# Four-layer conditioned transformer with attention, MLPs and one mixture-of-experts layer

A Trainium2 kernel in raw Bass, and a series of changes to it. Each change is traced through the code, then its result is given.

The kernel runs four layers over two sequences of 512 rows and 144 channels, as ten jobs in which the post-attention work of one phase overlaps the attention of another. Sync loads inputs and weights by DMA. Tensor does transposes and matmuls into PSUM banks such as `MISC`, `D0` and `D1`, scalar does the exponentials, tanh and modulation, vector does the norms, maxima and residuals, and gpsimd does the inverse square roots of the row norms and copies. Contractions over 144 channels are split into 128 rows and a `_tail` operand, whose row `ONE` carries the bias, if any, against a row of ones. Every order between engines comes from explicit semaphores: `Steps` gives the count to wait for per job and tile, and `misc_free` guards the shared `MISC` bank.

## The inputs

The reference program's inputs, by name, type and shape:

~~~text
x: float32 [2, 512, 144]
cond_1152: float32 [2, 144]
L0_cond_W_qkv: float32 [144, 432]
L0_cond_b_qkv: float32 [432]
L0_cond_W_proj: float32 [144, 144]
L0_cond_b_proj: float32 [144]
L0_cond_W_fc1: float32 [144, 576]
L0_cond_b_fc1: float32 [576]
L0_cond_W_fc2: float32 [576, 144]
L0_cond_b_fc2: float32 [144]
L0_cond_W_ada: float32 [144, 864]
L0_cond_b_ada: float32 [864]
L1_cond_g1: float32 [1]
L1_cond_g2: float32 [1]
L1_cond_qkv_w: float32 [432, 144]
L1_cond_qkv_b: float32 [432]
L1_cond_qg: float32 [1]
L1_cond_kg: float32 [1]
L1_cond_proj_w: float32 [144, 144]
L1_cond_proj_b: float32 [144]
L1_cond_fc1_w: float32 [576, 144]
L1_cond_fc1_b: float32 [576]
L1_cond_fc2_w: float32 [144, 576]
L1_cond_fc2_b: float32 [144]
L1_cond_ada_w: float32 [864, 144]
L1_cond_ada_b: float32 [864]
L2_cond_w_adaln: float32 [144, 864]
L2_cond_b_adaln: float32 [864]
L2_cond_w_qkv: float32 [144, 432]
L2_cond_b_qkv: float32 [432]
L2_cond_w_proj: float32 [144, 144]
L2_cond_b_proj: float32 [144]
L2_cond_w_gate: float32 [144, 4]
L2_cond_w1: float32 [4, 144, 576]
L2_cond_b1: float32 [4, 576]
L2_cond_w2: float32 [4, 576, 144]
L2_cond_b2: float32 [4, 144]
L3_cond_w_mod: float32 [144, 864]
L3_cond_b_mod: float32 [864]
L3_cond_w_qkv: float32 [144, 432]
L3_cond_b_qkv: float32 [432]
L3_cond_g_q: float32 [9]
L3_cond_g_k: float32 [9]
L3_cond_w_proj: float32 [144, 144]
L3_cond_b_proj: float32 [144]
L3_cond_w1: float32 [144, 576]
L3_cond_b1: float32 [576]
L3_cond_w2: float32 [576, 144]
L3_cond_b2: float32 [144]
~~~

## The kernel

This version passes the check below. Parts that the changes do not touch are left out, as marked.

~~~python
import math
from contextlib import ExitStack
import concourse.bass as bass
from concourse import mybir
ALU = mybir.AluOpType
ACT = mybir.ActivationFunctionType
AX = mybir.AxisListType
F32 = mybir.dt.float32
BF16 = mybir.dt.bfloat16
I32 = mybir.dt.int32
P = 128
B, L, C = 2, 512, 144
H, HD = 16, 9
TAIL = C - P
ONE = TAIL
FF = 4 * C
FC = -(-FF // P)
FR = FF - (FC - 1) * P
NT = L // P
NK = L // P
G = 4
NG = H // G
NE = 4
SPLIT = 3
BLOCK = 32
MROW = SPLIT * BLOCK
KW = (SPLIT - 1) * HD + BLOCK
OC = 32
STEPS = G * NK
LAYERS = 4
PHASES = LAYERS * B
JOBS = PHASES + 2
LN_EPS = 1e-6
TINY = 1e-24
GELU_CUBE = 0.044715
GELU_SCALE = (2 / math.pi) ** 0.5
FAR = 32.0
ROOT_GUESS = float(0x5F3759DF)
NORMED = (1, 3)
SHIFT1, SCALE1, SHIFT2, SCALE2 = range(4)
ADA = {SHIFT1: 0, SCALE1: 1, SHIFT2: 3, SCALE2: 4}
GATES = (2, 5)
def has_post(j):
    return j >= 2
def has_pre(j):
    return j < PHASES
def post_layer(j):
    return (j - 2) // 2
def pre_layer(j):
    return j // 2
def is_moe(j):
    return has_post(j) and post_layer(j) == 2
def normed(j):
    return has_pre(j) and pre_layer(j) in NORMED
def start_of(job, j, t):
    return j == job and isinstance(t, int) and t == 0
def experts(j):
    return (NE if is_moe(j) else 1) if has_post(j) else 0
class Steps:
    def __init__(self, sem, per):
        self.sem, self.per = sem, per
    def upto(self, j, t, k):
        return sum(NT * int(self.per(i)) for i in range(j)) + t * int(self.per(j)) + k
class Count:
    def __init__(self):
        self.base, self.n = 0, 0
    def loop(self, i, first, per):
        self.start, self.per = self.base + self.n, per
        self.base, self.n = self.start + (i - first) * per, 0
    def end_loop(self, count):
        assert self.n == self.per, f"counts in the loop's body: {self.n}"
        self.base, self.n = self.start + count * self.per, 0
    def value(self):
        return self.base + self.n
class Chain(Count):
    def __init__(self, eng, sem):
        super().__init__()
        self.eng, self.sem = eng, sem
    def __call__(self, ins):
        self.n += 1
        ins.then_inc(self.sem, 1)
        self.eng.wait_ge(self.sem, self.value())
def build(nc, a, out):
    with ExitStack() as ctx:
        def sb(name, shape, dt=F32):
            return ctx.enter_context(nc.sbuf_tensor(name, shape, dt))
        def sem(name):
            return ctx.enter_context(nc.semaphore(name))
        ps = ctx.enter_context(nc.psum_tensor("ps", [P, 8, 512], F32))
# ... lines 90 to 92 left out
        X = sb("X", [P, B * NT * C])
# ... lines 94 to 159 left out
        W = [wset[0], wset[1], wset[2], wset[0]]
# ... lines 161 to 163 left out
        W[2]["w2"] = big[:, 2 * NE * FF:].rearrange("p (e c n) -> p e c n", e=NE, c=FC)
        w_gate = sb("w_gate", [P, NE])
        w_gate_tail = sb("w_gate_tail", [P, NE])
        ada = big[:, 0:LAYERS * 6 * C].rearrange("p (l n) -> p l n", l=LAYERS)
        assert LAYERS * 6 * C <= 2 * NE * FF
        ada_tail = probs[:].rearrange("p k g q -> p (k g q)")[:, 0:LAYERS * 6 * C].rearrange(
            "p (l n) -> p l n", l=LAYERS)
# ... lines 171 to 176 left out
        raw_ada = raw2[:, 13 * C:20 * C].rearrange("p (r n) -> p r n", r=7)
        x_in = sem("x_in")
        c_in = sem("c_in")
        small_in = sem("small_in")
        ada_in = sem("ada_in")
        raw_in = sem("raw_in")
        w_in = [sem(f"w{n}_in") for n in range(LAYERS)]
        out_stored = sem("out_stored")
        ident_made = sem("ident_made")
        rows_cleared = sem("rows_cleared")
        presets = sem("presets")
        pool_presets = sem("pool_presets")
        half_ready = sem("half_ready")
        silu_exp = sem("silu_exp")
        tail_set = sem("tail_set")
        silu_ready = sem("silu_ready")
        turn_psum = sem("turn_psum")
        turn_sbuf = sem("turn_sbuf")
        mods_psum = sem("mods_psum")
        mods_ready = sem("mods_ready")
        gates_psum = sem("gates_psum")
        gates_ready = sem("gates_ready")
        weights_scaled = sem("weights_scaled")
# ... lines 200 to 211 left out
        def unit(p, u):
            return p * NG + u
# ... lines 214 to 267 left out
        def rows_of(rows, j, t, g):
            n = (j % B) * H + g * G
            return rows[0:MROW].rearrange("p (n l) -> p n l", l=L)[:, n:n + G, bass.ds(t * P, P)]
        hidden = ps[:].rearrange("p n f -> p (n f)")[:, D0 * 512 + 3 * P:(D1 + 1) * 512]
        flat_bend = bend[:].rearrange("p c q -> p (c q)")
        def group_of(m, p, u):
            n = (p % B) * NT
            return m[:].rearrange("p (t h d) -> p t h d", t=B * NT, d=HD)[:, n:n + NT, bass.ds(u * G, G), :]
        @block.sync
        def _(sp):
            n_small = [0]
            def rows(dst, src, s):
                sp.dma_start(dst, src).then_inc(s, 16)
            sp.dma_start(X[:].rearrange("p (t c) -> p t c", c=C),
                         a["x"].rearrange("b (t p) c -> p (b t) c", p=P)).then_inc(x_in, 16)
            cond = a["cond_1152"].rearrange("b c -> c b")
            sp.dma_start(cT[:], cond[0:P], allow_slow_non_contiguous=True).then_inc(c_in, 16)
            sp.dma_start(cT_tail[0:TAIL, :], cond[P:C], allow_slow_non_contiguous=True).then_inc(c_in, 16)
            ada_w = {0: "L0_cond_W_ada", 2: "L2_cond_w_adaln", 3: "L3_cond_w_mod"}
            ada_b = ["L0_cond_b_ada", "L1_cond_ada_b", "L2_cond_b_adaln", "L3_cond_b_mod"]
# ... lines 288 to 298 left out
            def flat(name):
                return a[name].rearrange("(o n) -> o n", o=1)
            def load(l, qkv, bqkv, proj, bproj, w1=None, b1=None, w2=None, b2=None):
                w, s = W[l], w_in[l]
                rows(w["qkv"][:], a[qkv][0:P], s)
                rows(w["qkv_tail"][0:TAIL], a[qkv][P:C], s)
                rows(w["qkv_tail"][ONE:ONE + 1], flat(bqkv), s)
                rows(w["proj"][:], a[proj][0:P], s)
                rows(w["proj_tail"][0:TAIL], a[proj][P:C], s)
                rows(w["proj_tail"][ONE:ONE + 1], flat(bproj), s)
                if w1:
                    rows(w["w1"][:, 0], a[w1][0:P], s)
                    rows(w["w1_tail"][0:TAIL, 0], a[w1][P:C], s)
                    rows(w["w1_tail"][ONE:ONE + 1, 0], flat(b1), s)
                    rows(w["w2"][:, 0, 0:FC - 1], a[w2][0:(FC - 1) * P].rearrange("(c p) n -> p c n", p=P), s)
                    rows(w["w2"][0:FR, 0, FC - 1], a[w2][(FC - 1) * P:FF], s)
                    rows(w["w2"][FR:FR + 1, 0, FC - 1], flat(b2), s)
            sp.wait_ge(rows_cleared, 1)
            load(0, *["L0_cond_" + n for n in ("W_qkv", "b_qkv", "W_proj", "b_proj",
                                               "W_fc1", "b_fc1", "W_fc2", "b_fc2")])
            w = W[1]
            rows(raw_qkv[:, 0:3], a["L1_cond_qkv_w"][0:3 * P].rearrange("(r p) n -> p r n", p=P), raw_in)
            rows(raw_qkv[0:3 * C - 3 * P, 3], a["L1_cond_qkv_w"][3 * P:3 * C], raw_in)
            rows(raw_proj[:, 0], a["L1_cond_proj_w"][0:P], raw_in)
            rows(raw_proj[0:TAIL, 1], a["L1_cond_proj_w"][P:C], raw_in)
            rows(raw_fc1[:, 0:4], a["L1_cond_fc1_w"][0:4 * P].rearrange("(r p) n -> p r n", p=P), raw_in)
            rows(raw_fc1[0:FR, 4], a["L1_cond_fc1_w"][4 * P:FF], raw_in)
            rows(raw_fc2[:, 0], a["L1_cond_fc2_w"][0:P], raw_in)
            rows(raw_fc2[0:TAIL, 1], a["L1_cond_fc2_w"][P:C], raw_in)
            rows(w["qkv_tail"][ONE:ONE + 1], flat("L1_cond_qkv_b"), w_in[1])
            rows(w["proj_tail"][ONE:ONE + 1], flat("L1_cond_proj_b"), w_in[1])
            rows(w["w1_tail"][ONE:ONE + 1, 0], flat("L1_cond_fc1_b"), w_in[1])
            rows(w["w2"][FR:FR + 1, 0, FC - 1], flat("L1_cond_fc2_b"), w_in[1])
            load(2, *["L2_cond_" + n for n in ("w_qkv", "b_qkv", "w_proj", "b_proj")])
            rows(w_gate[:], a["L2_cond_w_gate"][0:P], w_in[2])
            rows(w_gate_tail[0:TAIL], a["L2_cond_w_gate"][P:C], w_in[2])
            sp.wait_ge(mods_psum, 1)
            sp.wait_ge(gates_psum, len(gate_list))
            sp.wait_ge(rows_cleared, 2)
            w = W[2]
            w1, b1 = a["L2_cond_w1"], a["L2_cond_b1"]
            w2, b2 = a["L2_cond_w2"], a["L2_cond_b2"]
            rows(w["w1"], w1[:, 0:P].rearrange("e p n -> p e n"), w_in[2])
            rows(w["w1_tail"][0:TAIL], w1[:, P:C].rearrange("e p n -> p e n"), w_in[2])
            rows(w["w1_tail"][ONE:ONE + 1], b1.rearrange("(o e) n -> o e n", o=1), w_in[2])
            for e in range(NE):
                rows(w["w2"][:, e, 0:FC - 1], w2[e, 0:(FC - 1) * P].rearrange("(c p) n -> p c n", p=P), w_in[2])
            rows(w["w2"][0:FR, :, FC - 1], w2[:, (FC - 1) * P:FF].rearrange("e p n -> p e n"), w_in[2])
            rows(w["w2"][FR:FR + 1, :, FC - 1], b2.rearrange("(o e) n -> o e n", o=1), w_in[2])
            sp.wait_ge(mlp_psum.sem, mlp_psum.upto(3, NT, 0))
            load(3, *["L3_cond_" + n for n in ("w_qkv", "b_qkv", "w_proj", "b_proj", "w1", "b1", "w2", "b2")])
            y = out.rearrange("b (t p) c -> p (b t) c", p=P)
            for j in (PHASES, PHASES + 1):
                for t in range(NT):
                    sp.wait_ge(x_stored.sem, x_stored.upto(j, t, 1))
                    n = (j % B) * NT + t
                    sp.dma_start(y[:, n], X[:, n * C:(n + 1) * C]).then_inc(out_stored, 16)
            sp.wait_ge(out_stored, 16 * B * NT)
        SCALED = (1, 2, 3, 4)
        W_LOADS = [16 * 12, 16 * 4, 16 * (6 + 2 + 3 + NE + 2), 16 * 12]
        RAW_LOADS = 16 * 10
        ADA_LOADS = 16 * (2 * 3 + LAYERS)
        def misc_uses(j, A, M, N, D, R):
            return A + (G - 1) * M + N + D * experts(j) + 2 * NG * R
        def attended(p):
            n = 1
            for i in range(-1, p + 1):
                R = has_pre(i + 1)
# ... lines 367 to 371 left out
        def slots(eng, slot, count=None, per=None):
            def loop(p, last, parts):
                with eng.Fori(1, last + 1) as s:
                    if count:
                        count.loop(s, 1, per(p + 1, *parts))
                    slot(p, p + 1, s, *parts)
                if count:
                    count.end_loop(last)
# ... lines 380 to 382 left out
            for p in range(PHASES):
                R = has_pre(p + 1)
# ... lines 385 to 392 left out
        ROWS = (6, 7, 8, 9, 10, 11, 12, 13)
        VALUES, TURN = 1, 3
        TURNOVER_ROWS = (6, 7, 9, 11, 13, 15, 17, 19)
        TURNOVER_MAX = 8
        def fc1_at(e):
            return FC1 + e * FC2
        def added_at(j):
            return fc1_at(experts(j)) if has_post(j) else 1
        def length(j, s, M, D, R):
            n = STEPS + (TURNOVER_MAX if is_turnover(s) else 0)
            if not M and is_turnover(s):
                n = TURN + 1
            return max(n, added_at(j) + 2 if D else 0)
        def is_turnover(s):
            return isinstance(s, int) and s == NG
        def of_maxima(p, s):
            return (p + 1, 0, TURNOVER_MAX) if is_turnover(s) else (p, s + 1, 0)
        def rows_at(n, s):
            table = TURNOVER_ROWS if is_turnover(s) else ROWS
            return table.index(n) if n in table else None
        @block.tensor
        def _(pe):
            pe.wait_ge(ident_made, 1)
            pe.wait_ge(raw_in, RAW_LOADS)
            for n, (src, dst) in enumerate(turns):
# ... lines 418 to 420 left out
                pe.transpose(ps[0:m, n % 8, 0:k], src, ident[0:k, 0:k]).then_inc(turn_psum, 1)
            pe.wait_ge(turn_sbuf, len(turns))
            pe.wait_ge(ada_in, ADA_LOADS)
            pe.wait_ge(silu_ready, 2)
            for l in range(LAYERS):
                for i in range(4):
# ... lines 427 to 431 left out
                    last = pe.matmul(ps[0:TAIL, 1, o:o + B], ada_tail[0:ONE + 1, l, c0 + P:c0 + C],
                                     sT_tail[0:ONE + 1, :], start=False, stop=True)
            last.then_inc(mods_psum, 1)
            for n, (l, g, b) in enumerate(gate_list):
                if n >= 6:
# ... lines 437 to 439 left out
                pe.matmul(ps[:, bank, 0:C], sB_tail[0:ONE + 1, b], ada_tail[0:ONE + 1, l, c0:c0 + C],
                          start=False, stop=True).then_inc(gates_psum, 1)
            pe.wait_ge(mods_ready, 1)
            pe.wait_ge(gates_ready, len(gate_list))
            pe.wait_ge(presets, 1)
            pe.wait_ge(pool_presets, 1)
            misc = Count()
            def use_misc():
                pe.wait_ge(misc_free, misc.value() + 1)
                misc.n += 1
            def score_keys(p, u, n, rows_stored):
                kt, h = divmod(n, G)
                if kt == 0 and h == G - 1:
                    pe.wait_ge(misc_free, rows_stored + 2)
                pe.wait_ge(exp_done, unit(p, u) * STEPS + n + 1)
                head = ((p % B) * H + u * G + h) * L
                pe.matmul(ps[:, KEYB + n % 2], k_rows[:, bass.ds(head + kt * P, P)],
                          q_rows[:, bass.ds(head, L)], start=True, stop=True).then_inc(key_scores, 1)
            def score_queries(p, u, n):
                h, qt = divmod(n, NT)
                pe.wait_ge(max_taken, unit(p, u) * STEPS + n + 1)
                head = ((p % B) * H + u * G + h) * L
                pe.matmul(ps[:, MAXB + n % 2], q_rows[0:MROW, bass.ds(head + qt * P, P)],
                          k_rows[0:MROW, bass.ds(head, L)], start=True, stop=True).then_inc(max_scores, 1)
            def turn_max(p, s, h):
                pe.wait_ge(max_split, unit(p, s) * G + h + 1)
                use_misc()
                for qt in range(NT):
                    last = pe.matmul(ps[MROW:MROW + 2, MISC, qt * P:(qt + 1) * P], mx_parts[:, h, qt, :],
                                     identb[:], start=True, stop=True)
                last.then_inc(max_rows, 1)
            def values(p, u, kt):
                pe.wait_ge(exp_done, unit(p, u) * STEPS + (kt + 1) * G + 2)
# ... lines 473 to 478 left out
                if kt == NK - 1:
                    last.then_inc(pv_done, 1)
            def turn_attn(p, u):
                pe.wait_ge(attn_t_ready, unit(p, u) + 2)
                use_misc()
                for qt in range(NT):
                    last = pe.transpose(ps[:, MISC, qt * P:(qt + 1) * P], attn_t[:, qt * P:(qt + 1) * P], ident[:])
                last.then_inc(attn_psum, 1)
            def turn_x(j, t, k):
                pe.wait_ge(x_normed.sem, x_normed.upto(j, t, k))
                pe.transpose(ps[:, D0, 0:P], xn[:, 0:P], ident[:])
                pe.transpose(ps[0:TAIL, D0, P:2 * P], xn[:, P:C], ident[:]).then_inc(xT_psum.sem, 1)
            def post(n, j, t):
                l = post_layer(j)
                if n == O:
                    pe.wait_ge(hT_ready.sem, hT_ready.upto(j, t, 0))
                    if not start_of(2, j, t):
                        pe.wait_ge(hid_ready.sem, hid_ready.upto(j, t, 0))
                    pe.wait_ge(o_staged.sem, o_staged.upto(j, t, 1))
                    pe.transpose(ps[:, D0, 0:P], o_tile[:, 0:P], ident[:])
                    pe.transpose(ps[0:TAIL, D0, P:2 * P], o_tile[:, P:C], ident[:]).then_inc(oT_psum.sem, 1)
                if n == PROJ:
                    if isinstance(t, int) and t == 0 and j % 2 == 0:
                        pe.wait_ge(w_in[l], W_LOADS[l])
                        pe.wait_ge(weights_scaled, SCALED[l])
                    pe.wait_ge(oT_ready.sem, oT_ready.upto(j, t, 1))
                    w = W[l]
                    pe.matmul(ps[:, D0, 0:C], oT[:], w["proj"][:], start=True, stop=False)
                    pe.matmul(ps[:, D0, 0:C], oT_tail[:], w["proj_tail"][:],
                              start=False, stop=True).then_inc(proj_psum.sem, 1)
                if n == X1:
                    turn_x(j, t, 1)
                if n == FC1:
                    pe.wait_ge(hT_ready.sem, hT_ready.upto(j, t, 1))
                    pe.wait_ge(parts_ready.sem, parts_ready.upto(j, t, 0))
                    if is_moe(j):
                        pe.matmul(ps[:, D0, 0:NE], hT[:], w_gate[:], start=True, stop=False)
                        pe.matmul(ps[:, D0, 0:NE], hT_tail[:], w_gate_tail[:],
                                  start=False, stop=True).then_inc(logits_psum.sem, 1)
                        pe.wait_ge(logits_read.sem, logits_read.upto(j, t, 1))
                for e in range(experts(j) + 1):
                    if n == fc1_at(e):
                        if e:
                            pe.wait_ge(hid_ready.sem, hid_ready.upto(j, t, e))
                        if e < experts(j):
                            fc1(j, t, e)
                        if e:
                            fc2(j, t, e - 1)
            def pre(n, j, t):
# ... lines 528 to 530 left out
                if n == QKV:
                    if isinstance(t, int) and t == 0 and j % 2 == 0:
                        pe.wait_ge(w_in[l], W_LOADS[l])
                        pe.wait_ge(weights_scaled, SCALED[l])
                    pe.wait_ge(hT_ready.sem, hT_ready.upto(j, t, 1 + has_post(j)))
                    if not has_post(j) and not start_of(0, j, t):
                        pe.wait_ge(parts_ready.sem, parts_ready.upto(j, t, 0))
                    w = W[l]
                    pe.matmul(ps[:, D1, 0:3 * C], hT[:], w["qkv"][:], start=True, stop=False)
                    pe.matmul(ps[:, D1, 0:3 * C], hT_tail[:], w["qkv_tail"][:],
                              start=False, stop=True).then_inc(qkv_psum.sem, 1)
            def turn_rows(j, t, i):
                if i == 0:
                    pe.wait_ge(parts_ready.sem, parts_ready.upto(j, t, 1))
                use_misc()
                g, parts, step = i // 2, k_parts if i % 2 else q_parts, HD if i % 2 else 0
                for h in range(G):
                    for r in range(SPLIT):
                        last = pe.matmul(ps[r * BLOCK:(r + 1) * BLOCK, MISC, h * P:(h + 1) * P],
                                         parts[:, g * G + h, r * step:r * step + BLOCK], identb[:],
                                         start=True, stop=True)
                last.then_inc(rows_psum.sem, 1)
            def fc1(j, t, e):
                w = W[post_layer(j)]
                for c in range(FC):
                    m = min(P, FF - c * P)
                    o = ps[0:m, D1, c * P:(c + 1) * P] if c < FC - 1 else ps[0:m, D0, 3 * P:4 * P]
                    pe.matmul(o, w["w1"][:, e, c * P:c * P + m], hT[:], start=True, stop=False)
                    last = pe.matmul(o, w["w1_tail"][:, e, c * P:c * P + m], hT_tail[:],
                                     start=False, stop=True)
                last.then_inc(hid_psum.sem, 1)
            def fc2(j, t, e):
                w = W[post_layer(j)]
                use_misc()
                for c in range(FC):
                    last = pe.matmul(ps[:, MISC, 0:C], hid[:, (c + 1) % FC, :], w["w2"][:, e, c, :],
                                     start=(c == 0), stop=(c == FC - 1))
                last.then_inc(mlp_psum.sem, 1)
            def slot(p, j, s, A, M, N, D, R):
                rows_stored = misc.value()
                mp, mg, m0 = of_maxima(p, s)
                for n in range(length(j, s, M, D, R)):
                    m = n - m0
                    if A and n < STEPS:
                        score_keys(p, s, n, rows_stored)
                    if M and 0 <= m < STEPS:
                        if is_turnover(s) and m == 0:
                            pe.wait_ge(misc_free, misc.value() + 1)
                        score_queries(mp, mg, m)
                    if A and n == 0:
                        turn_max(p, s, G - 1)
                    if A and n % G == 1 and G < n < STEPS:
                        values(p, s, n // G - 1)
                    if M and m % NT == 1 and NT < m < STEPS:
                        turn_max(mp, mg, m // NT - 1)
                    if N and n == VALUES:
                        values(p, s - 1, NK - 1)
                    if N and n == TURN:
                        turn_attn(p, s - 1)
                    if R and rows_at(n, s) is not None:
                        turn_rows(j, s - 1, rows_at(n, s))
                    if R:
                        pre(n, j, s - 1)
                    if D and has_post(j):
                        post(n, j, s)
            slots(pe, slot, misc, misc_uses)
        @block.scalar
        def _(act):
            act.wait_ge(c_in, 32)
            act.wait_ge(tail_set, 1)
            act.activation(sT[:], cT[:], ACT.Exp, scale=-1.0)
            act.activation(sT_tail[0:TAIL], cT_tail[0:TAIL], ACT.Exp, scale=-1.0).then_inc(silu_exp, 1)
            for n, (l, g, b) in enumerate(gate_list):
                act.wait_ge(gates_psum, n + 1)
                act.activation(gate[:, l, g, b], ps[:, 2 + n % 6, 0:C],
                               ACT.Tanh if l == 1 else ACT.Copy).then_inc(gates_ready, 1)
            act.wait_ge(mods_ready, 1)
            act.wait_ge(presets, 1)
            def exps(p, u, n):
                act.wait_ge(key_scores, unit(p, u) * STEPS + n + 1)
                act.activation(probs[:, n // G, n % G], ps[:, KEYB + n % 2], ACT.Exp).then_inc(exp_done, 1)
            def store_max(p, s, h):
                act.wait_ge(max_rows, unit(p, s) * G + h + 1)
                head = ((p % B) * H + s * G + h) * L
                act.activation(q_rows[MROW:MROW + 2, bass.ds(head, L)], ps[MROW:MROW + 2, MISC],
                               ACT.Copy).then_inc(misc_free, 1)
            def modulate(j, t, k, l, first):
                b = j % B
                act.wait_ge(xT_psum.sem, xT_psum.upto(j, t, k))
                act.activation(hT[:], ps[:, D0, 0:P], ACT.Identity,
                               bias=mod[:, l, first, b:b + 1], scale=mod[:, l, first + 1, b:b + 1])
                act.activation(hT_tail[0:TAIL], ps[0:TAIL, D0, P:2 * P], ACT.Identity,
                               bias=mod_tail[0:TAIL, l, first, b:b + 1],
                               scale=mod_tail[0:TAIL, l, first + 1, b:b + 1]).then_inc(hT_ready.sem, 1)
            def square_hidden(j, t, e):
                act.wait_ge(hid_psum.sem, hid_psum.upto(j, t, e + 1))
                act.activation(flat_bend, hidden, ACT.Square, scale=GELU_CUBE ** 0.5).then_inc(hid_squared.sem, 1)
            def tanh_hidden(j, t, e):
                act.wait_ge(hid_inner.sem, hid_inner.upto(j, t, e + 1))
                act.activation(flat_bend, flat_bend, ACT.Tanh, scale=GELU_SCALE).then_inc(hid_tanh.sem, 1)
            def post(n, j, t):
                if n == O:
                    act.wait_ge(oT_psum.sem, oT_psum.upto(j, t, 1))
                    act.activation(oT[:], ps[:, D0, 0:P], ACT.Copy)
                    act.activation(oT_tail[0:TAIL], ps[0:TAIL, D0, P:2 * P], ACT.Copy).then_inc(oT_ready.sem, 1)
                if n == X1:
                    modulate(j, t, 1, post_layer(j), SHIFT2)
# ... lines 638 to 663 left out
            def store_q(j, t, g):
                act.wait_ge(rows_psum.sem, rows_psum.upto(j, t, 2 * g + 1))
                act.activation(rows_of(q_rows, j, t, g), ps[0:MROW, MISC].rearrange("p (h q) -> p h q", h=G),
                               ACT.Copy).then_inc(misc_free, 1)
            def slot(p, j, s, A, M, N, D, R):
                mp, mg, m0 = of_maxima(p, s)
                for n in range(length(j, s, M, D, R)):
                    m = n - m0
                    if A and n < STEPS:
                        exps(p, s, n)
                    if A and n == 0:
                        store_max(p, s, G - 1)
                    if M and m % NT == 1 and NT < m < STEPS:
                        store_max(mp, mg, m // NT - 1)
                    if N and n == VALUES:
                        act.wait_ge(pv_done, unit(p, s - 1) + 2)
                        act.activation(attn_t[:], ps[:, OUTB], ACT.Copy).then_inc(attn_t_ready, 1)
                    if R and rows_at(n, s) in (0, 2, 4, 6):
                        store_q(j, s - 1, rows_at(n, s) // 2)
                    if R:
                        pre(n, j, s - 1)
                    if D and has_post(j):
                        post(n, j, s)
            slots(act, slot)
        @block.vector
        def _(dve):
            link = Chain(dve, vchain)
            def scale_weights(l):
                w = W[l]
                if l not in NORMED:
                    for m in (w["qkv"][:, 0:C], w["qkv_tail"][0:ONE + 1, 0:C]):
                        dve.tensor_scalar(m, m, HD ** -0.5, None, ALU.mult)
                m = w["w2"][:, :, 0:FC - 1]
                dve.tensor_scalar(m, m, 0.5, None, ALU.mult)
                m = w["w2"][0:FR, :, FC - 1]
                dve.tensor_scalar(m, m, 0.5, None, ALU.mult)
                m = w["w2"][FR:FR + 1, :, FC - 1]
                dve.tensor_scalar(m, m, 0.5 / FAR, None, ALU.mult).then_inc(weights_scaled, 1)
            for w in wset:
                for name in ("qkv_tail", "proj_tail", "w1_tail"):
                    if name in w and (w is not wset[2] or name != "w1_tail"):
                        dve.memset(w[name][:], 0.0)
            for w in W[0], W[1], W[2]:
                dve.memset(w["w2"][FR:P, :, FC - 1], 0.0)
            dve.memset(w_gate_tail[:], 0.0).then_inc(rows_cleared, 1)
            dve.memset(q_parts[:], 0.0)
            dve.memset(k_parts[:], 0.0)
            dve.memset(oT_tail[:], 1.0)
            dve.memset(hT_tail[:], 1.0)
            dve.memset(half[:], -0.5).then_inc(half_ready, 1)
            dve.memset(bend[:], 0.0)
            dve.memset(q_rows[MROW:P], 0.0)
            dve.memset(sT_tail[:], 1.0).then_inc(tail_set, 1)
            dve.memset(hid[:], 0.0).then_inc(presets, 1)
            dve.memset(rest[:], 0.0).then_inc(misc_free, 1)
            dve.memset(mx[:], 0.0).then_inc(exp_done, 1)
            dve.memset(st[:], 0.0).then_inc(exp_done, 1)
            dve.memset(mv[:], 0.0).then_inc(max_taken, 1)
            dve.memset(var[:], 0.0).then_inc(max_taken, 1)
# ... lines 723 to 725 left out
            dve.wait_ge(silu_exp, 1)
            link(dve.tensor_scalar(sT[:], sT[:], 1.0, None, ALU.add))
            link(dve.tensor_scalar(sT_tail[0:TAIL], sT_tail[0:TAIL], 1.0, None, ALU.add))
            link(dve.reciprocal(sT[:], sT[:]))
            link(dve.reciprocal(sT_tail[0:TAIL], sT_tail[0:TAIL]))
# ... lines 731 to 746 left out
            link(dve.tensor_scalar(head_gain[:, 0], head_gain[:, 0], HD ** -0.5, None, ALU.mult))
            dve.wait_ge(mods_psum, 1)
            for m, r, bank in ((mod, P, 0), (mod_tail, TAIL, 1)):
                link(dve.tensor_copy(m[0:r].rearrange("p l i b -> p (l i b)"), ps[0:r, bank, 0:LAYERS * 4 * B]))
                for i in (SCALE1, SCALE2):
                    link(dve.tensor_scalar(m[0:r, :, i], m[0:r, :, i], 1.0, None, ALU.add))
                    g = 0 if i == SCALE1 else 1
                    link(dve.tensor_scalar(m[0:r, 1, i], m[0:r, 1, i], one_gain[0:r, g:g + 1], None, ALU.mult))
            dve.wait_ge(gates_ready, len(gate_list))
            link(dve.memset(ps[FR:P, D0, 3 * P:4 * P], 0.0))
            dve.memset(ps[FR:FR + 1, D0, 3 * P:4 * P], FAR).then_inc(mods_ready, 1)
            dve.wait_ge(x_in, 16)
            dve.wait_ge(pool_presets, 1)
            def maxima(p, s, n):
                h, qt = divmod(n, NT)
                dve.wait_ge(max_scores, unit(p, s) * STEPS + n + 1)
                dve.tensor_reduce(mx[:, h, qt:qt + 1], ps[:, MAXB + n % 2], AX.X, ALU.max).then_inc(max_taken, 1)
            def split_max(p, s, h):
                dve.wait_ge(max_taken, unit(p, s) * STEPS + (h + 1) * NT + 2)
                link(dve.tensor_copy(mx_parts[:, h, :, 0], mx[:, h]))
                dve.tensor_tensor(mx_parts[:, h, :, 1], mx[:, h], mx_parts[:, h, :, 0],
                                  ALU.subtract).then_inc(max_split, 1)
            def normalize(p, u):
                dve.wait_ge(attn_psum, unit(p, u) + 1)
                o = ps[:, MISC].rearrange("p (t h r) -> p t h r", t=NT, h=G)
                link(dve.reciprocal(rsum[:], o[:, :, :, HD]))
                dve.tensor_tensor(group_of(attn, p, u), o[:, :, :, 0:HD], rsum[:].unsqueeze(3).broadcast_to([P, NT, G, HD]),
                                  ALU.mult).then_inc(misc_free, 1)
            def norm_sum(l, x):
                if l == 1:
                    link(dve.tensor_tensor_reduce(tmp[:], x[:], x[:], 1.0, 0.0, ALU.mult, ALU.add, st[:, 0:1]))
                    dve.tensor_scalar(var[:], st[:, 0:1], TINY, None, ALU.max).then_inc(var_ready.sem, 1)
                else:
                    link(dve.bn_stats(st[:], x[:]))
                    dve.memset(pause[:], 0.0)
                    link(dve.bn_aggr(mv[:], st[:]))
                    dve.tensor_scalar(var[:], mv[:, 1:2], LN_EPS, None, ALU.add).then_inc(var_ready.sem, 1)
            def norm(j, t, k, l, x):
                if not (start_of(0, j, t) and k == 1):
                    dve.wait_ge(xT_psum.sem, xT_psum.upto(j, t, k - 1))
                dve.wait_ge(rstd_ready.sem, rstd_ready.upto(j, t, k))
                if l == 1:
                    dve.tensor_scalar(xn[:], x[:], rstd[:], None, ALU.mult).then_inc(x_normed.sem, 1)
                else:
                    dve.tensor_scalar(xn[:], x[:], mv[:, 0:1], rstd[:], ALU.subtract,
                                      ALU.mult).then_inc(x_normed.sem, 1)
            def route(j, t):
                dve.wait_ge(logits_psum.sem, logits_psum.upto(j, t, 1))
                dve.tensor_copy(lg[:], ps[:, D0, 0:NE]).then_inc(logits_read.sem, 1)
                dve.wait_ge(logits_read.sem, logits_read.upto(j, t, 1))
                dve.tensor_reduce(neg_top[:], lg[:], AX.X, ALU.max, negate=True).then_inc(top_ready.sem, 1)
                own = lg[:].unsqueeze(2).broadcast_to([P, NE, NE])
                other = lg[:].unsqueeze(1).broadcast_to([P, NE, NE])
                dve.tensor_tensor(above[:], other, own, ALU.is_gt)
                link(dve.tensor_tensor(ties[:], other, own, ALU.is_equal))
                link(dve.tensor_tensor(ties[:], ties[:], earlier[:], ALU.mult))
                link(dve.tensor_tensor(above[:], above[:], ties[:], ALU.add))
                link(dve.tensor_reduce(rank[:], above[:], AX.X, ALU.add))
                link(dve.tensor_scalar(rank[:], rank[:], 1.5, None, ALU.is_lt))
                dve.wait_ge(gate_exp.sem, gate_exp.upto(j, t, 1))
                link(dve.tensor_tensor(cw[:], gex[:], rank[:], ALU.mult))
                link(dve.tensor_reduce(gsum[:], cw[:], AX.X, ALU.add))
                link(dve.reciprocal(gsum[:], gsum[:]))
                link(dve.tensor_scalar(cw[:], cw[:], gsum[:], None, ALU.mult))
            def take_mlp(j, t, e):
                l, b = post_layer(j), j % B
                dve.wait_ge(mlp_psum.sem, mlp_psum.upto(j, t, e + 1))
                out = ps[:, MISC, 0:C]
                if not is_moe(j):
                    dve.tensor_tensor(tmp[:], out, gate[:, l, 1, b], ALU.mult).then_inc(mlp_read.sem, 1)
                elif e == 0:
                    dve.tensor_scalar(acc[:], out, cw[:, 0:1], None, ALU.mult).then_inc(mlp_read.sem, 1)
                else:
                    dve.scalar_tensor_tensor(out=acc[:], in0=out, scalar=cw[:, e:e + 1], in1=acc[:],
                                             op0=ALU.mult, op1=ALU.add).then_inc(mlp_read.sem, 1)
                dve.wait_ge(mlp_read.sem, mlp_read.upto(j, t, e + 1))
                dve.memset(pause[:], 0.0).then_inc(misc_free, 1)
                if e + 1 < experts(j):
                    return
                if is_moe(j):
                    link(dve.tensor_tensor(tmp[:], acc[:], gate[:, l, 1, b], ALU.mult))
                dve.tensor_tensor(X[:, bass.ds((b * NT + t) * C, C)], xa[:], tmp[:],
                                  ALU.add).then_inc(x_stored.sem, 1)
                link(dve.tensor_tensor(xm[:], xa[:], tmp[:], ALU.add))
            def root_heads():
                link(dve.tensor_scalar(newton[:].bitcast(I32), hvar[:].bitcast(I32), 1, None,
# ... lines 833 to 841 left out
            def hidden_inner(j, t, e):
                dve.wait_ge(hid_squared.sem, hid_squared.upto(j, t, e + 1))
                dve.scalar_tensor_tensor(out=flat_bend, in0=flat_bend, scalar=1.0, in1=hidden, op0=ALU.add,
                                         op1=ALU.mult).then_inc(hid_inner.sem, 1)
            def hidden_outer(j, t, e):
                dve.wait_ge(hid_tanh.sem, hid_tanh.upto(j, t, e + 1))
                if e:
                    dve.wait_ge(mlp_psum.sem, mlp_psum.upto(j, t, e))
                dve.scalar_tensor_tensor(out=hid[:].rearrange("p c q -> p (c q)"), in0=flat_bend, scalar=1.0,
                                         in1=hidden, op0=ALU.add, op1=ALU.mult).then_inc(hid_ready.sem, 1)
            def normalize_heads(j, t):
                src = ps[:, D1, 0:2 * C].rearrange("p (h d) -> p h d", d=HD)
# ... lines 854 to 917 left out
            def pre(n, j, t):
                if n == CENTRE and normed(j):
                    normalize_heads(j, t)
                if n == (SPLIT_QK if normed(j) else CENTRE):
                    split_qk(j, t)
            def store_k(j, t, g):
                dve.wait_ge(rows_psum.sem, rows_psum.upto(j, t, 2 * g + 2))
                dve.tensor_scalar(rows_of(k_rows, j, t, g), ps[0:MROW, MISC].rearrange("p (h q) -> p h q", h=G),
                                  1.0, None, ALU.mult).then_inc(misc_free, 1)
# ... lines 927 to 936 left out
            def slot(p, j, s, A, M, N, D, R):
                if isinstance(s, int) and s == 0 and j in (3, 5):
                    dve.wait_ge(w_in[2 if j == 3 else 3], W_LOADS[2 if j == 3 else 3])
                    scale_weights(2 if j == 3 else 3)
                mp, mg, m0 = of_maxima(p, s)
                for n in range(length(j, s, M, D, R)):
                    m = n - m0
                    if M and 0 <= m < STEPS:
                        maxima(mp, mg, m)
                        if m % NT == NT - 1:
                            split_max(mp, mg, m // NT)
                    if N and n == TURN:
                        normalize(p, s - 1)
                    if R and rows_at(n, s) in (1, 3, 5, 7):
                        store_k(j, s - 1, rows_at(n, s) // 2)
                    if R:
                        pre(n, j, s - 1)
                    if D:
                        residual(n, j, s)
            slots(dve, slot, link, links)
        @block.gpsimd
        def _(pool):
            link = Chain(pool, pchain)
            for m in (ident, identb):
                link(pool.memset(m[:], 0.0))
                link(pool.affine_select(out=m[:], in_=m[:], compare_op=ALU.not_equal, fill=1.0, base=0,
                                        pattern=[[-1, P]], channel_multiplier=1))
            pool.memset(v_unit[:], 0.0).then_inc(ident_made, 1)
            pool.wait_ge(ident_made, 1)
            link(pool.memset(v_unit[:, :, :, HD:HD + 1], 1.0))
            link(pool.memset(earlier[:], 0.0))
            for e in range(1, NE):
                link(pool.memset(earlier[:, e, 0:e], 1.0))
            pool.wait_ge(mods_psum, 1)
            pool.wait_ge(gates_psum, len(gate_list))
            pool.memset(W[2]["w1_tail"], 0.0).then_inc(rows_cleared, 1)
            pool.wait_ge(rows_cleared, 2)
            pool.wait_ge(turn_sbuf, len(turns))
            pool.memset(k_rows[MROW:P], -1.0).then_inc(pool_presets, 1)
            pool.wait_ge(pool_presets, 1)
            pool.wait_ge(half_ready, 1)
            def root(steps, ready, j, t, k, dst, src):
                pool.wait_ge(ready.sem, ready.upto(j, t, k))
                pool.tensor_tensor(dst, src, half[:], ALU.pow).then_inc(steps.sem, 1)
                pool.wait_ge(steps.sem, steps.upto(j, t, k))
            def stage_v(p, u):
                pool.wait_ge(pv_done, unit(p, u) + 1)
                pool.tensor_copy(v_unit[:, :, :, 0:HD], group_of(v_all, p, u)).then_inc(v_staged, 1)
                pool.wait_ge(v_staged, unit(p, u) + 1)
            def slot(p, j, s, A, M, N, D, R):
                if D and has_post(j):
                    pool.wait_ge(misc_free, attended(j - 2) + 1)
                    if not start_of(2, j, s):
                        pool.wait_ge(oT_psum.sem, oT_psum.upto(j, s, 0))
                    pool.tensor_copy(o_tile[:], attn[:, bass.ds(((j % B) * NT + s) * C, C)]).then_inc(o_staged.sem, 1)
                    pool.wait_ge(o_staged.sem, o_staged.upto(j, s, 1))
                if A:
                    pool.wait_ge(v_stored.sem, v_stored.upto(p, NT, 0))
                    stage_v(p, s)
                if D and has_post(j):
                    root(rstd_ready, var_ready, j, s, 1, rstd[:], var[:])
                if D and has_pre(j):
                    root(rstd_ready, var_ready, j, s, 1 + has_post(j), rstd[:], var[:])
            slots(pool, slot)
_OUTS = [((2, 512, 144), "float32")]
def kernel(**inputs):
# ... lines 1003 to 1008 left out
    for name, value in inputs.items():
        v = _np.ascontiguousarray(value)
        arrays[f"in_{name}_dram"] = v
        args[name] = nc.dram_tensor(f"in_{name}_dram", v.shape, _mybir.dt.from_np(v.dtype), kind="ExternalInput").ap()
    shape, dtype = _OUTS[0]
    out = nc.dram_tensor("out_0_dram", shape, _mybir.dt.from_np(_np.dtype(dtype)), kind="ExternalOutput").ap()
# ... lines 1015 to 1018 left out
~~~

## The check

Each version is built for the chip and then run in the instruction-level simulator with its race detector on. The run must end, and the outputs must be finite and agree with the reference within bounds. A version can fail by a data race (a PSUM bank conflict among them), a semaphore race, a deadlock, NaN or inf, wrong values, a read of memory that it has not written, or a refusal by the build. The simulator fills memory that was never written with NaN and refuses most reads of bytes that still belong to an earlier tile.

## Change 1, to the kernel above

~~~diff
--- before.py
+++ after.py
@@ -334,7 +334,6 @@
             rows(w_gate_tail[0:TAIL], a["L2_cond_w_gate"][P:C], w_in[2])
             sp.wait_ge(mods_psum, 1)
             sp.wait_ge(gates_psum, len(gate_list))
-            sp.wait_ge(rows_cleared, 2)
             w = W[2]
             w1, b1 = a["L2_cond_w1"], a["L2_cond_b1"]
             w2, b2 = a["L2_cond_w2"], a["L2_cond_b2"]
~~~

The change removes the `sp.wait_ge(rows_cleared, 2)` that stood before the loads of `W[2]`'s `w1`, `w1_tail` and `w2`. Two things are to be checked: whether the DMAs into `W[2]["w1_tail"]` are ordered after gpsimd's memset of that buffer, and whether `mods_psum` and `gates_psum` order the loads into `big` after the last reads of `ada`.

gpsimd passes `pool.wait_ge(mods_psum, 1)` and `pool.wait_ge(gates_psum, len(gate_list))`, then runs `pool.memset(W[2]["w1_tail"], 0.0).then_inc(rows_cleared, 1)`. Vector's `w_gate_tail` memset brings `rows_cleared` to 1, and this memset brings it to 2. Sync's remaining wait on that semaphore asks for 1, which vector's increment satisfies. The two waits left just before these loads are for the same two counts that release gpsimd.

So one event releases both engines. The DMA `rows(w["w1_tail"][0:TAIL], ...)` writes 16 partitions of the buffer that the memset fills, and no count orders the two writes. If the memset lands second, the experts' tail weights become zeros. The bias row at `ONE` is exposed in the same way.

`ada` is `big[:, 0:LAYERS * 6 * C]`, 3456 columns. Its readers are the modulation and gate matmuls, whose ends raise `mods_psum` and `gates_psum`. The Trainium skill's TensorE page states that matmuls complete in program order, so those waits do cover the reads. The unordered pair is the two writes to `W[2]["w1_tail"]`.

Verdict: it fails with a data race.

Result: the version failed with a data race.

~~~text
RaceCondition: Single-core race (core 0)
WRITE(big) without proper synchronization with prior op WRITE(big) which is Pool instruction #16, but this WRITE is only synchronized with Pool instructions through #10. The current op is SDMA packets on HWDGE queue of SP (qSPDynamicHW) engines 0,1,2,3,4,5,6,7,8,9,10,11,12,13,14,15 (#54 on engine 0).
Prior Instruction I-17512 :  PL Memset wait:S[gates_psum]>=16 out=[dt.float32@big_set+2304:[[7488, 128], [1, 2304]]] mode=Const constant=0  update:S[rows_cleared]++1
Current Instruction I-109 :  SP DMACopy out=[dt.float32@big_set+2304:[[7488, 16], [576, 4], [1, 576]]] in=[dt.float32@in_L2_cond_w1_dram_set+73728:[[576, 16], [82944, 4], [1, 576]]] queue=qSPDynamicHW mode=Copy oob_is_err=True cce_op=AluOpType.bypass single_packet=False ant_dge_precooked=True  update:S[w2_in]+=16
~~~

## Change 2, to the kernel above

~~~diff
--- before.py
+++ after.py
@@ -183,7 +183,6 @@
         w_in = [sem(f"w{n}_in") for n in range(LAYERS)]
         out_stored = sem("out_stored")
         ident_made = sem("ident_made")
-        rows_cleared = sem("rows_cleared")
         presets = sem("presets")
         pool_presets = sem("pool_presets")
         half_ready = sem("half_ready")
@@ -313,7 +312,6 @@
                     rows(w["w2"][:, 0, 0:FC - 1], a[w2][0:(FC - 1) * P].rearrange("(c p) n -> p c n", p=P), s)
                     rows(w["w2"][0:FR, 0, FC - 1], a[w2][(FC - 1) * P:FF], s)
                     rows(w["w2"][FR:FR + 1, 0, FC - 1], flat(b2), s)
-            sp.wait_ge(rows_cleared, 1)
             load(0, *["L0_cond_" + n for n in ("W_qkv", "b_qkv", "W_proj", "b_proj",
                                                "W_fc1", "b_fc1", "W_fc2", "b_fc2")])
             w = W[1]
@@ -334,7 +332,6 @@
             rows(w_gate_tail[0:TAIL], a["L2_cond_w_gate"][P:C], w_in[2])
             sp.wait_ge(mods_psum, 1)
             sp.wait_ge(gates_psum, len(gate_list))
-            sp.wait_ge(rows_cleared, 2)
             w = W[2]
             w1, b1 = a["L2_cond_w1"], a["L2_cond_b1"]
             w2, b2 = a["L2_cond_w2"], a["L2_cond_b2"]
@@ -504,7 +501,7 @@
                     pe.wait_ge(oT_ready.sem, oT_ready.upto(j, t, 1))
                     w = W[l]
                     pe.matmul(ps[:, D0, 0:C], oT[:], w["proj"][:], start=True, stop=False)
-                    pe.matmul(ps[:, D0, 0:C], oT_tail[:], w["proj_tail"][:],
+                    pe.matmul(ps[:, D0, 0:C], oT_tail[0:ONE + 1, :], w["proj_tail"][0:ONE + 1, :],
                               start=False, stop=True).then_inc(proj_psum.sem, 1)
                 if n == X1:
                     turn_x(j, t, 1)
@@ -513,7 +510,7 @@
                     pe.wait_ge(parts_ready.sem, parts_ready.upto(j, t, 0))
                     if is_moe(j):
                         pe.matmul(ps[:, D0, 0:NE], hT[:], w_gate[:], start=True, stop=False)
-                        pe.matmul(ps[:, D0, 0:NE], hT_tail[:], w_gate_tail[:],
+                        pe.matmul(ps[:, D0, 0:NE], hT_tail[0:TAIL, :], w_gate_tail[0:TAIL, :],
                                   start=False, stop=True).then_inc(logits_psum.sem, 1)
                         pe.wait_ge(logits_read.sem, logits_read.upto(j, t, 1))
                 for e in range(experts(j) + 1):
@@ -537,7 +534,7 @@
                         pe.wait_ge(parts_ready.sem, parts_ready.upto(j, t, 0))
                     w = W[l]
                     pe.matmul(ps[:, D1, 0:3 * C], hT[:], w["qkv"][:], start=True, stop=False)
-                    pe.matmul(ps[:, D1, 0:3 * C], hT_tail[:], w["qkv_tail"][:],
+                    pe.matmul(ps[:, D1, 0:3 * C], hT_tail[0:ONE + 1, :], w["qkv_tail"][0:ONE + 1, :],
                               start=False, stop=True).then_inc(qkv_psum.sem, 1)
             def turn_rows(j, t, i):
                 if i == 0:
@@ -556,14 +553,15 @@
                     m = min(P, FF - c * P)
                     o = ps[0:m, D1, c * P:(c + 1) * P] if c < FC - 1 else ps[0:m, D0, 3 * P:4 * P]
                     pe.matmul(o, w["w1"][:, e, c * P:c * P + m], hT[:], start=True, stop=False)
-                    last = pe.matmul(o, w["w1_tail"][:, e, c * P:c * P + m], hT_tail[:],
+                    last = pe.matmul(o, w["w1_tail"][0:ONE + 1, e, c * P:c * P + m], hT_tail[0:ONE + 1, :],
                                      start=False, stop=True)
                 last.then_inc(hid_psum.sem, 1)
             def fc2(j, t, e):
                 w = W[post_layer(j)]
                 use_misc()
                 for c in range(FC):
-                    last = pe.matmul(ps[:, MISC, 0:C], hid[:, (c + 1) % FC, :], w["w2"][:, e, c, :],
+                    k = P if c < FC - 1 else FR + 1
+                    last = pe.matmul(ps[:, MISC, 0:C], hid[0:k, (c + 1) % FC, :], w["w2"][0:k, e, c, :],
                                      start=(c == 0), stop=(c == FC - 1))
                 last.then_inc(mlp_psum.sem, 1)
             def slot(p, j, s, A, M, N, D, R):
@@ -699,13 +697,6 @@
                 dve.tensor_scalar(m, m, 0.5, None, ALU.mult)
                 m = w["w2"][FR:FR + 1, :, FC - 1]
                 dve.tensor_scalar(m, m, 0.5 / FAR, None, ALU.mult).then_inc(weights_scaled, 1)
-            for w in wset:
-                for name in ("qkv_tail", "proj_tail", "w1_tail"):
-                    if name in w and (w is not wset[2] or name != "w1_tail"):
-                        dve.memset(w[name][:], 0.0)
-            for w in W[0], W[1], W[2]:
-                dve.memset(w["w2"][FR:P, :, FC - 1], 0.0)
-            dve.memset(w_gate_tail[:], 0.0).then_inc(rows_cleared, 1)
             dve.memset(q_parts[:], 0.0)
             dve.memset(k_parts[:], 0.0)
             dve.memset(oT_tail[:], 1.0)
@@ -967,10 +958,6 @@
             link(pool.memset(earlier[:], 0.0))
             for e in range(1, NE):
                 link(pool.memset(earlier[:, e, 0:e], 1.0))
-            pool.wait_ge(mods_psum, 1)
-            pool.wait_ge(gates_psum, len(gate_list))
-            pool.memset(W[2]["w1_tail"], 0.0).then_inc(rows_cleared, 1)
-            pool.wait_ge(rows_cleared, 2)
             pool.wait_ge(turn_sbuf, len(turns))
             pool.memset(k_rows[MROW:P], -1.0).then_inc(pool_presets, 1)
             pool.wait_ge(pool_presets, 1)
~~~

The change drops the zero fills of weight padding and the `rows_cleared` semaphore, and limits the tail matmuls to the loaded rows. Two things are to be checked: whether every narrowed slice, `w["w2"][0:k, e, c, :]` included, keeps each data and bias row and no unwritten one, and whether the accesses that the removed waits ordered, gpsimd's `k_rows` memset included, remain ordered.

`TAIL` and `ONE` are both 16. `load` writes rows `0:TAIL` and row `ONE` of the tails, and layer 1 has its bias at row `ONE` too and its data rows from the transposes of its raw weights, so `0:ONE + 1` keeps 16 data rows and the bias row. `w_gate_tail` has 16 loaded rows and no bias, so `0:TAIL` drops only products with former zeros. `FC` is 5 and `FR` is 64: chunk 4 of `w2` holds 64 data rows and the bias at row 64, and `k` is 65. It meets `hid` chunk (4 + 1) % 5 = 0, the chunk from `D0` with `FAR` in row `FR`. Chunks 0 to 3 keep 128 rows. Every narrowed slice is exact.

Sync's two removed waits ordered DMAs after the weight fills, and those fills are deleted too, so no fill is left to order. `mods_psum` and `gates_psum` still precede the loads into `big`.

gpsimd's `k_rows` memset keeps `pool.wait_ge(turn_sbuf, len(turns))`. The `mods_psum` and `gates_psum` waits it loses covered readers of `ada` and `ada_tail`, which lie in `big` and `probs`, and its `rows_cleared` wait covered fills that are deleted too. It still raises `pool_presets`, awaited by tensor and vector before they use `k_rows`.

Verdict: it passes the check.

Result: the version passed the check.

## Change 3, to the kernel above

~~~diff
--- before.py
+++ after.py
@@ -313,7 +313,6 @@
                     rows(w["w2"][:, 0, 0:FC - 1], a[w2][0:(FC - 1) * P].rearrange("(c p) n -> p c n", p=P), s)
                     rows(w["w2"][0:FR, 0, FC - 1], a[w2][(FC - 1) * P:FF], s)
                     rows(w["w2"][FR:FR + 1, 0, FC - 1], flat(b2), s)
-            sp.wait_ge(rows_cleared, 1)
             load(0, *["L0_cond_" + n for n in ("W_qkv", "b_qkv", "W_proj", "b_proj",
                                                "W_fc1", "b_fc1", "W_fc2", "b_fc2")])
             w = W[1]
~~~

The change removes the `sp.wait_ge(rows_cleared, 1)` that stood before the sync engine's `load(0, ...)`. Two things are to be checked: whether `load(0, ...)` writes its tail rows and `w2` rows only after vector's memsets of the same bytes, and whether the layer 1 bias rows and `w_gate_tail`, loaded before the wait for `rows_cleared` at 2, are ordered after their memsets.

Vector's stream opens with fills: `dve.memset(w[name][:], 0.0)` covers all partitions of `qkv_tail`, `proj_tail` and `w1_tail` of `wset[0]`, and `dve.memset(w["w2"][FR:P, :, FC - 1], 0.0)` covers rows 64 to 127. The `w_gate_tail` memset closes them and raises `rows_cleared` to 1. The deleted line was sync's wait for that count. `load(0, ...)` first writes `w["qkv"]`, which has no fill, and then `w["qkv_tail"][0:TAIL]`, 16 partitions that vector's first fill also writes. No semaphore now stands between them, so the fill can land after the DMA and erase the weights. In `w2`, rows `0:FR` do not meet the fill, but the bias row `FR` does.

The layer 1 bias rows go to row `ONE` of the `W[1]` tails and row `FR` of its `w2`, and `w_gate_tail[0:TAIL]` follows. All are filled by vector and all are issued before `sp.wait_ge(rows_cleared, 2)`, so they are unordered as well. The `qkv_tail` DMA of `load(0, ...)` is issued ahead of them and is met first.

Verdict: it fails with a data race.

Result: the version failed with a data race.

~~~text
RaceCondition: Single-core race (core 0)
WRITE(wqkv_tail0) without proper synchronization with prior op WRITE(wqkv_tail0) which is DVE instruction #1, but this WRITE is only synchronized with DVE instructions through #0. The current op is SDMA packets on HWDGE queue of SP (qSPDynamicHW) engines 0,1,2,3,4,5,6,7,8,9,10,11,12,13,14,15 (#22 on engine 0).
Prior Instruction I-12742 : DVE Memset out=[dt.float32@wqkv_tail0_set:[[432, 128], [1, 432]]] mode=Const constant=0 
Current Instruction I-74 :  SP DMACopy out=[dt.float32@wqkv_tail0_set:[[432, 16], [1, 432]]] in=[dt.float32@in_L0_cond_W_qkv_dram_set+55296:[[432, 16], [1, 432]]] queue=qSPDynamicHW mode=Copy oob_is_err=True cce_op=AluOpType.bypass single_packet=False ant_dge_precooked=True  update:S[w0_in]+=16
~~~

## Change 4, on top of change 2

~~~diff
--- before.py
+++ after.py
@@ -801,8 +801,10 @@
                 link(dve.tensor_scalar(cw[:], cw[:], gsum[:], None, ALU.mult))
             def take_mlp(j, t, e):
                 l, b = post_layer(j), j % B
+                if e + 1 < experts(j):
+                    dve.wait_ge(hid_squared.sem, hid_squared.upto(j, t, e + 2))
                 dve.wait_ge(mlp_psum.sem, mlp_psum.upto(j, t, e + 1))
-                out = ps[:, MISC, 0:C]
+                out = ps[:, D0, 0:C]
                 if not is_moe(j):
                     dve.tensor_tensor(tmp[:], out, gate[:, l, 1, b], ALU.mult).then_inc(mlp_read.sem, 1)
                 elif e == 0:
~~~

The change makes `take_mlp` read `ps[:, D0, 0:C]` in place of `ps[:, MISC, 0:C]`, and adds a wait on `hid_squared` when another expert follows. Two things are to be checked: whether `ps[:, D0, 0:C]` holds the output of `fc2` when `take_mlp` reads it, and whether the new `hid_squared` count is reached without needing work that vector does later.

`fc2` writes `ps[:, MISC, 0:C]`. Columns `0:C` of `D0` were written by the projection and then by `turn_x(j, t, 1)`, so `take_mlp` would take mostly transposed `xn` for the MLP output. Values are compared only when the run has ended, while the race detector acts during it.

The `hid_squared` count comes from `square_hidden(j, t, e + 1)` after `fc1(j, t, e + 1)`, which waits for expert `e`'s `hid_ready`. Tensor issues that `fc1` before `fc2(j, t, e)`, which `take_mlp` awaits anyway, so on tensor this chain needs no later vector result.

The bank decides. Job 9 has no `pre` and no attention phase 8 beside it. After tile 0's `fc2`, tensor reaches step `O` of tile 1, which waits for tile 0's `hT_ready` and `hid_ready`, both raised before that `fc2`, and for `o_staged`, gpsimd's copy. None follows vector's read. The `misc_free` count raised after the read is first awaited in tile 1's `fc2`. The `o_tile` transposes into `ps[0:TAIL, D0, P:2 * P]` and vector's read of `D0` share a bank and quadrant, unordered.

Verdict: it fails with a data race.

Result: the version failed with a data race.

~~~text
PsumBankConflict: PSUM bank conflict (core 0): DVE READ(ps) and the earlier PE WRITE(ps) both use PSUM bank 6, partitions 0-31, and nothing orders them: the earlier instruction is PE instruction #6505 and engine DVE is only synchronized with PE instructions through #6503. Two engines may not access one 2048-byte PSUM bank within the same 32-partition quadrant at the same time, reads included and whether or not their bytes overlap (here partitions 0-15 on PE and 0-127 on DVE): the bank is one single-ported RAM per partition and the hardware does not arbitrate. On trn2 the NEFF runs to completion and NRT reports TRAINIUM_NC_ERROR_TYPE_PSUM_COLLISION (NRT_EXEC_COMPLETED_WITH_ERR, code 1004), a colliding read can return corrupted data and a colliding Activation or DVE write is mostly dropped; measured for every pairing of a PE write, an Activation read or write and a DVE read or write in one block, clean across quadrants and across banks. Order the two with a semaphore wait, or put them on different banks. (neuron-cc's scheduler fences such pairs, in a pass concourse does not run; Tile serializes the accesses to each PSUM bank.)
[cut]
~~~
